# A change to a kernel

A Trainium2 kernel in raw Bass. Each change is traced through the code before it is run; then its result is given, and at the end why.

## The inputs

From the reference program:

~~~python
kernel_name = 'mk_adj_ffn_d2_adj_r2_3c74ca'
~~~

The reference program's inputs, by name, type and shape:

~~~text
x: float32 [128, 64, 128]
adj: int32 [128, 64, 64]
nodemask: float32 [128, 64]
L0_gnn_weight: float32 [3, 128, 128]
L0_gnn_w_ih: float32 [384, 128]
L0_gnn_w_hh: float32 [384, 128]
L0_gnn_b_ih: float32 [384]
L0_gnn_b_hh: float32 [384]
L0_ffn_Wg: float32 [8, 128]
L0_ffn_bg: float32 [8]
L0_ffn_W1: float32 [8, 512, 128]
L0_ffn_b1: float32 [8, 512]
L0_ffn_W2: float32 [8, 128, 512]
L0_ffn_b2: float32 [8, 128]
L1_gnn_W_fwd: float32 [128, 128]
L1_gnn_W_bwd: float32 [128, 128]
L1_gnn_W_loop: float32 [128, 128]
L1_gnn_Wg_fwd: float32 [128, 128]
L1_gnn_Wg_bwd: float32 [128, 128]
L1_gnn_Wg_loop: float32 [128, 128]
L1_gnn_b_fwd: float32 [39, 128]
L1_gnn_b_bwd: float32 [39, 128]
L1_gnn_b_loop: float32 [1, 128]
L1_gnn_bg_fwd: float32 [39, 128]
L1_gnn_bg_bwd: float32 [39, 128]
L1_gnn_bg_loop: float32 [1, 128]
L1_ffn_Wr: float32 [128, 8]
L1_ffn_br: float32 [8]
L1_ffn_ln_g: float32 [8, 128]
L1_ffn_ln_b: float32 [8, 128]
L1_ffn_W1: float32 [8, 128, 512]
L1_ffn_b1: float32 [8, 512]
L1_ffn_W2: float32 [8, 512, 128]
L1_ffn_b2: float32 [8, 128]
~~~

## The kernel

This version passes the check below. Parts that the changes do not touch are left out, as marked.

~~~python
import math
from contextlib import ExitStack
import concourse.bass as bass
from concourse import mybir
F32 = mybir.dt.float32
F16 = mybir.dt.float16
I32 = mybir.dt.int32
ALU = mybir.AluOpType
ACT = mybir.ActivationFunctionType
AX_X = mybir.AxisListType.X
P = 128
NODES = 64
E = 8
HID = 512
CH = HID // P
LAYERS = 3
QUAD = 4
GT = 4
# ... lines 19 to 28 left out
PS = AS * WS
# ... lines 30 to 33 left out
def wait_from(eng, sem, value):
    if not isinstance(value, int) or value > 0:
        eng.wait_ge(sem, value)
# ... lines 37 to 40 left out
def program(nc, ins, out):
    TOK = ins["x"].shape[0] * NODES
    NT = TOK // P
    NG = NT // GT
# ... lines 45 to 51 left out
    with ExitStack() as ctx:
        def sb(name, shape, dt, c=ctx):
            return c.enter_context(nc.sbuf_tensor(name, shape, dt))
# ... lines 55 to 60 left out
        X = sb("X", [P, NT, P], F32)
        ADJ = sb("ADJ", [P, NT, NODES], I32)
        MASK = sb("MASK", [P, NT, P], F16)
# ... lines 64 to 67 left out
        ROWS = ROWS32[:, :, :].bitcast(F16)
        ident = sb("ident", [P, P], F16)
        identf = sb("identf", [P, P], F32)
        before = sb("before", [P, P], F16)
# ... lines 72 to 76 left out
        WHH = sb("WHH", [P, 2, 3 * P], F16)
        WIH = sb("WIH", [P, LAYERS, 2, 3 * P], F16)
# ... lines 79 to 87 left out
        WREL = sb("WREL", [P, 3, 2, 2 * P], F16)
        WGATE = sb("WGATE", [P, 2, 2, E], F16)
        VT = sb("VT", [P, 112], F32)
# ... lines 91 to 93 left out
        S = sb("S", [P, NT, E], F32)
# ... lines 95 to 149 left out
def setup(nc, block, keep, over, ins, k):
    X, ADJ, MASK = k["X"], k["ADJ"], k["MASK"]
    banks, VT, NT, NBLK = k["banks"], k["VT"], k["NT"], k["NBLK"]
    ident, identf = k["ident"], k["identf"]
    with ExitStack() as ctx:
        def sb(name, shape, dt):
            return ctx.enter_context(nc.sbuf_tensor(name, shape, dt))
        def sem(name):
            return keep.enter_context(nc.semaphore(name))
# ... lines 159 to 175 left out
        def _(sp):
# ... lines 177 to 200 left out
            sp.dma_start(X[:, :, :], k["x_v"]).then_inc(x_loaded, 16)
# ... lines 202 to 256 left out
        def _(dve):
# ... lines 258 to 262 left out
            def split(hi, lo, src, scale):
                link(dve.tensor_scalar(hi, src, scale, None, ALU.mult))
                dve.scalar_tensor_tensor(out=lo, in0=src, scalar=scale, in1=hi, op0=ALU.mult, op1=ALU.subtract)
# ... lines 266 to 278 left out
            dve.tensor_scalar(k["gru_b"][:, 3:4], VT[:, k["C_HH"] + 2:k["C_HH"] + 3], PS, None, ALU.mult)
            link(dve.tensor_copy(k["gru_b"][:, 2:3], VT[:, k["C_IH"] + 2:k["C_IH"] + 3]))
            dve.tensor_scalar(k["gru_b"][:, 4:5], k["gru_b"][:, 1:2], -1.0, None, ALU.mult)
            split(k["WGATE"][:, 0, 0, :], k["WGATE"][:, 0, 1, :], VT[:, k["C_WG"]:k["C_WG"] + E], WS)
            split(k["WHH"][:, 0, :], k["WHH"][:, 1, :], flat(ST[:, 3:6, :]), WS)
            for l in range(LAYERS):
                dve.wait_ge(small_ps, 14 + l)
                dve.tensor_copy(prod[:, l, :], banks[l][:, 0:3 * P]).then_inc(small_sb, 1)
            dve.wait_ge(small_sb, 7)
            for l in range(LAYERS):
                split(k["WIH"][:, l, 0, :], k["WIH"][:, l, 1, :], prod[:, l, :], WS)
            for n in range(3):
                dve.wait_ge(small_ps, 17 + n)
                link(dve.tensor_copy(prod[:, 3 + n, P:2 * P], banks[n][:, 0:P]))
                link(dve.tensor_copy(prod[:, 3 + n, 0:P], banks[n][:, P:2 * P]))
                split(k["WREL"][:, n, 0, :], k["WREL"][:, n, 1, :], prod[:, 3 + n, 0:2 * P], WS)
            dve.wait_ge(adj_loaded, 16)
            dve.wait_ge(mask_zero, 1)
            rows = k["revidx"][:, :].rearrange("p (e o) -> p e o", o=1).to_broadcast([P, E, E])
            cols = k["revidx"][:, :].rearrange("p (o e) -> p o e", o=1).to_broadcast([P, E, E])
            dve.tensor_tensor(k["upto"][:, :, :], cols, rows, ALU.is_ge)
            for h in range(2):
                part = slice(h * NODES, (h + 1) * NODES)
                dve.tensor_scalar(MASK[part, :, part], ADJ[part, :, :], 0, None, ALU.not_equal)
def tile_of(buf, t):
    return flat(buf[:, bass.ds(t, 1), :])
def tiles_of(buf, t, n):
    return buf[:, bass.ds(t, n), :]
def passes(pe, out, lhs, rhs, start, stop):
    pe.matmul(out, lhs(0), rhs(0), start=start, stop=False, skip_group_check=True)
    pe.matmul(out, lhs(0), rhs(1), start=False, stop=False, skip_group_check=True)
    return pe.matmul(out, lhs(1), rhs(0), start=False, stop=stop, skip_group_check=True)
def part_norm(dve, k, x_of, st, mv, sems, n, var=None):
    stats_done, aggr_done, var_done = sems[0:3]
    dve.memset(k["hold"][:, :], 0.0)
    for q in range(GT):
        i = dve.bn_stats(st[:, q, :], x_of(q))
    i.then_inc(stats_done, 1)
    dve.wait_ge(stats_done, n)
    dve.memset(k["hold"][:, :], 0.0)
    for q in range(GT):
        i = dve.bn_aggr(mv[:, q, :], st[:, q, :])
    i.then_inc(aggr_done, 1)
    dve.wait_ge(aggr_done, n)
    dve.tensor_scalar(mv[:, :, 1] if var is None else var, mv[:, :, 1], EPS, None, ALU.add).then_inc(var_done, 1)
def root(pool, k, mv, rstd, sems, n, var=None):
    pool.wait_ge(sems[2], n)
    pool.tensor_tensor(rstd[:, :], mv[:, :, 1] if var is None else var, k["mhalf"][:, 0:GT], ALU.pow).then_inc(sems[3], 1)
def finish_norm(dve, x_of, out_of, mv, rstd, sems, n):
    dve.wait_ge(sems[3], n)
    for q in range(GT):
        i = dve.tensor_scalar(out_of(q), x_of(q), mv[:, q, 0:1], rstd[:, q:q + 1], ALU.subtract, ALU.mult)
    i.then_inc(sems[4], 1)
def lo_part(dve, out, src, hi):
    return dve.scalar_tensor_tensor(out=out, in0=src, scalar=AS, in1=hi, op0=ALU.mult, op1=ALU.subtract)
def staggered(eng, n, ring, stages):
    deepest = max(d for d, _ in stages)
    first = -(-(deepest + ring) // ring)
    def step(s, j):
        for d, do in stages:
            if not isinstance(s, int) or 0 <= s - d < n:
                do(s - d, (j - d) % ring)
    for s in range(min(first * ring, n + deepest)):
        step(s, s % ring)
    if first < n // ring:
        with eng.Fori(first, n // ring) as i:
            for j in range(ring):
                step(ring * i + j, j)
    for s in range(max(first, n // ring) * ring, n + deepest):
        step(s, s % ring)
def first_norm(nc, block, keep, over, ins, k):
    X, ROWS, NG, ident, banks = k["X"], k["ROWS"], k["NG"], k["ident"], k["banks"]
    W = (k["W1"], k["W2"])
    PARTS, WIDE = 4, E * HID // 4
    with ExitStack() as ctx:
        def sb(name, shape):
            return [ctx.enter_context(nc.sbuf_tensor(f"n_{name}{p}", shape, F32)) for p in range(2)]
        def sem(name):
            return keep.enter_context(nc.semaphore("n_" + name))
        norm, st, mv, rstd = sb("norm", [P, GT, P]), sb("st", [P, GT, 6]), sb("mv", [P, GT, 2]), sb("rstd", [P, GT])
# ... lines 359 to 364 stand in the diff
        piece = lambda buf, i: buf[:, i % PARTS * WIDE:(i % PARTS + 1) * WIDE]
        @block.sync
        def _(sp):
            sp.dma_start(stage[0][:, :].rearrange("p (n d) -> p n d", d=P),
                         ins["L0_ffn_W1"].rearrange("e (c p) d -> p (e c) d", p=P)).then_inc(loaded[0], 16)
            sp.dma_start(stage[1][:, :].rearrange("p (e h) -> p e h", e=E),
                         ins["L0_ffn_W2"].rearrange("e d h -> d e h")).then_inc(loaded[1], 16)
# ... lines 372 to 381 stand in the diff
                lo_part(dve, rows[:, :, P:2 * P], norm[p][:, :, :], rows[:, :, 0:P]).then_inc(lo, 1)
            def fine(i):
                dve.wait_ge(w_hi, i + 1)
                dve.scalar_tensor_tensor(out=piece(SPL[:, 1, :], i), in0=piece(stage[i // PARTS], i), scalar=WS,
                                         in1=piece(SPL[:, 0, :], i), op0=ALU.mult, op1=ALU.subtract).then_inc(w_lo, 1)
            for s in range(NG + 2):
                if s < NG:
                    stats(s, s % 2)
                if 0 <= s - 2:
                    los(s - 2, s % 2)
                if 0 <= s - 1 < NG:
                    norms(s - 1, (s - 1) % 2)
                if 0 <= s - 6 < 2 * PARTS:
                    fine(s - 6)
# ... lines 396 to 402 stand in the diff
                wait_from(act, w_ps, 2 * (i - PARTS) + 2)
                act.activation(piece(SPL[:, 0, :], i), piece(stage[i // PARTS], i), ACT.Copy, scale=WS).then_inc(w_hi, 1)
            def turned(i):
                for s in range(2):
                    act.wait_ge(w_ps, 2 * i + s + 1)
                    act.activation(piece(W[i // PARTS][:, s, :], i), banks[(2 * i + s) % 8][:, :].bitcast(F16),
                                   ACT.Copy).then_inc(w_sb, 1)
            for g in range(NG):
                his(g, g % 2)
                if 0 <= g - 4 < 2 * PARTS:
                    coarse(g - 4)
                if 0 <= g - 6 < 2 * PARTS:
                    turned(g - 6)
        @block.tensor
        def _(pe):
            for i in range(2 * PARTS):
                for s in range(2):
                    pe.wait_ge((w_hi, w_lo)[s], i + 1)
                    wait_from(pe, w_sb, 2 * i + s - 7)
                    for n in range(8):
                        t = pe.transpose(banks[(2 * i + s) % 8][:, n * 64:(n + 1) * 64].bitcast(F16),
                                         piece(SPL[:, s, :], i)[:, n * P:(n + 1) * P], ident[:, :])
                    t.then_inc(w_ps, 1)
        @block.gpsimd
        def _(pool):
            staggered(pool, NG, 2, [(0, lambda g, p: root(pool, k, mv[p], rstd[p], lns, g + 1))])
class Route:
    def __init__(self, nc, ctx, keep, k, tag, T, room=None):
        def sb(name, shape, dt=F32):
            return ctx.enter_context(nc.sbuf_tensor(tag + "_" + name, shape, dt))
        def sem(name):
            return keep.enter_context(nc.semaphore(tag + "_" + name))
        wide = sb("wide", [P, 6 * T * E]) if room is None else room
        part = lambda a, n: wide[:, a * T * E:(a + n) * T * E]
        pair = lambda a: part(a, 2).rearrange("p (c t e) -> p c t e", c=2, e=E)
        single = lambda a: part(a, 1).rearrange("p (t e) -> p t e", e=E)
        self.tmp, self.hot = pair(0), pair(2)
        self.rest, self.slot = single(4), single(5)
        self.top = [sb(f"top{c}", [P, T]) for c in range(2)]
        self.second, self.gap = sb("second", [P, T]), sb("gap", [P, T])
        self.row = sb("row", [P, 2, T])
        self.both = sb("both", [P, T, E], F16)
        self.chain, self.picked, self.gapped, self.ranked, self.weighed, self.placed = (
            sem(n) for n in ("chain", "picked", "gapped", "ranked", "weighed", "placed"))
        self.links = 0
def tag_of(k, t0, n, word):
    return k["ROWS32"][:, t0:t0 + n, P + word:P + word + 1].bitcast(F32)
def by_tile(a, T):
    return a.rearrange("p (t o) -> p t o", o=1).to_broadcast([P, T, E])
def by_expert(a, T):
    return a.rearrange("p (o e) -> p o e", o=1).to_broadcast([P, T, E])
def linked(dve, R):
    def link(i):
        R.links += 1
        i.then_inc(R.chain, 1)
        dve.wait_ge(R.chain, R.links)
    return link
def first_choice(dve, k, R, t0, T):
    link = linked(dve, R)
    S, revidx = tiles_of(k["S"], t0, T), by_expert(k["revidx"][:, :], T)
    tmp, hot, rest = R.tmp[:, 0, 0:T, :], R.hot[:, 0, 0:T, :], R.rest[:, 0:T, :]
    who = tag_of(k, t0, T, 3)
    link(dve.tensor_reduce(R.top[0][:, 0:T], S, AX_X, ALU.max))
    link(dve.tensor_tensor(tmp, S, by_tile(R.top[0][:, 0:T], T), ALU.is_equal))
    link(dve.tensor_tensor(tmp, tmp, revidx, ALU.mult))
    link(dve.tensor_reduce(who, tmp, AX_X, ALU.max))
    link(dve.tensor_tensor(hot, revidx, who.to_broadcast([P, T, E]), ALU.is_equal))
    link(dve.scalar_tensor_tensor(out=rest, in0=hot, scalar=-BIG, in1=S, op0=ALU.mult, op1=ALU.add))
    link(dve.tensor_reduce(R.top[1][:, 0:T], rest, AX_X, ALU.max))
    dve.tensor_tensor(R.gap[:, 0:T], R.top[0][:, 0:T], R.top[1][:, 0:T], ALU.subtract).then_inc(R.gapped, 1)
def second_choice(dve, k, R, T):
    link = linked(dve, R)
    revidx = by_expert(k["revidx"][:, :], T)
    tmp, hot, rest = R.tmp[:, 1, 0:T, :], R.hot[:, 1, 0:T, :], R.rest[:, 0:T, :]
    link(dve.tensor_tensor(tmp, rest, by_tile(R.top[1][:, 0:T], T), ALU.is_equal))
    link(dve.tensor_tensor(tmp, tmp, revidx, ALU.mult))
    link(dve.tensor_reduce(R.second[:, 0:T], tmp, AX_X, ALU.max))
    link(dve.tensor_tensor(hot, revidx, by_tile(R.second[:, 0:T], T), ALU.is_equal))
    dve.tensor_tensor(R.both[:, 0:T, :], R.hot[:, 0, 0:T, :], hot, ALU.add).then_inc(R.picked, 1)
def weigh(act, k, R, b, t0, T):
    act.wait_ge(R.gapped, b + 1)
    act.activation(k["prob"][:, t0:t0 + T], R.gap[:, 0:T], ACT.Sigmoid, scale=1 / PS)
    act.activation(tag_of(k, t0, T, 1), R.gap[:, 0:T].rearrange("p (t o) -> p t o", o=1), ACT.Sigmoid, scale=-1 / PS)\
# ... lines 486 to 516 left out
        def sb(name, shape):
            return ctx.enter_context(nc.sbuf_tensor(tag + "_" + name, shape, F32))
# ... lines 519 to 608 left out
def gated_graph(nc, block, keep, over, ins, k, sent):
    X, MASK, ROWS, WHH, WIH, ADJ, S = (k[n] for n in ("X", "MASK", "ROWS", "WHH", "WIH", "ADJ", "S"))
# ... lines 611 to 618 left out
    with ExitStack() as ctx:
        def sb(name, shape, dt):
            return ctx.enter_context(nc.sbuf_tensor(name, shape, dt))
        def sem(name):
            return keep.enter_context(nc.semaphore("a_" + name))
# ... lines 624 to 626 left out
        R, Z, Y = ([sb(f"a_{n}{j}", [P, GW], F32) for j in two] for n in ("R", "Z", "Y"))
# ... lines 628 to 630 left out
        norm = [sb(f"a_norm{j}", [P, GT, P], F32) for j in two]
        xT = [sb(f"a_xT{j}", [P, 2, GW], F16) for j in two]
        st, mv = ([sb(f"a_{n}{j}", [P, GT, w], F32) for j in two] for n, w in (("st", 6), ("mv", 2)))
        rstd = [sb(f"a_rstd{j}", [P, GT], F32) for j in two]
# ... lines 635 to 644 left out
        lns = [sem(n) for n in ("stats", "aggr", "var", "rstd", "norm")]
# ... lines 646 to 671 left out
        def _(sp):
# ... lines 673 to 681 left out
            def turn(g):
                sp.wait_ge(s_lo, g + 1)
                wait_from(sp, s_ps, g - 1)
                for q in range(GT):
                    sp.dma_start_transpose(xT[g % 2][:, :, q * P:(q + 1) * P], tile_of(ROWS, GT * g + q)[:, 0:2 * P])\
# ... lines 687 to 703 left out
        def _(pe):
# ... lines 705 to 710 left out
            def aggregate(m, it, l, p):
# ... lines 712 to 714 left out
                for q in range(GT):
                    t = GT * (QUAD * it + p) + q
                    for s in range(2):
                        h = tok[p][:, s, q, :] if l else tile_of(ROWS, t)[:, s * P:(s + 1) * P]
                        i = pe.matmul(AG[:, q * P:(q + 1) * P], h, tile_of(MASK, t),
# ... lines 720 to 729 left out
            def start(g):
                wait_from(pe, begun, g)
                for q in range(GT):
                    for s in range(2):
                        i = pe.matmul(TR[:, q * P:(q + 1) * P], tile_of(ROWS, GT * g + q)[:, s * P:(s + 1) * P],
# ... lines 735 to 746 left out
            def late_turn(p):
# ... lines 748 to 750 left out
                for s in range(2):
                    for q in range(GT):
                        i = pe.transpose(TRh[:, s, q * P:(q + 1) * P],
                                         tile_of(ROWS, GT * g + q)[:, s * P:(s + 1) * P], ident[:, :])
# ... lines 755 to 838 left out
        def _(act):
# ... lines 840 to 851 left out
            def reset(n):
                act.wait_ge(r_ps, n + 1)
                act.activation(R[n % 2][:, :], BR[:, :], ACT.Sigmoid, bias=gru_b[:, 0:1], scale=1 / PS)\
                    .then_inc(r_sb, 1)
            def counter(n):
                act.wait_ge(z_ps, n + 1)
                act.activation(Y[n % 2][:, :], BZ[:, :], ACT.Sigmoid, bias=gru_b[:, 4:5], scale=-1 / PS)\
                    .then_inc(y_sb, 1)
            def update(n):
                act.activation(Z[n % 2][:, :], BZ[:, :], ACT.Sigmoid, bias=gru_b[:, 1:2], scale=1 / PS)\
                    .then_inc(z_sb, 1)
            def new(n):
                act.wait_ge(t2, n + 1)
                act.activation(TT[n % 2][:, :], TT[n % 2][:, :], ACT.Tanh, bias=gru_b[:, 2:3], scale=1 / PS)\
# ... lines 866 to 870 left out
            def his(g):
                act.wait_ge(lns[4], g + 1)
                act.activation(tiles_of(ROWS, GT * g, GT)[:, :, 0:P], norm[g % 2][:, :, :], ACT.Copy, scale=AS)\
# ... lines 874 to 883 left out
            def parts(m):
                for i in pieces_at(m):
# ... lines 886 to 888 left out
                    act.activation(cut[i % 2][:, 0, :], raw[i % 4], ACT.Copy, scale=gain[:, i:i + 1] if i < E else WS)\
# ... lines 890 to 927 left out
        def _(dve):
# ... lines 929 to 931 left out
            def end(g):
                xg = flat(tiles_of(X, GT * g, GT))
# ... lines 934 to 966 left out
            def stats(g):
                dve.wait_ge(x_new, g + 1)
                part_norm(dve, k, lambda q: tile_of(X, GT * g + q), st[g % 2], mv[g % 2], lns, g + 1)
            def norms(g):
                wait_from(dve, s_lo, g - 1)
                finish_norm(dve, lambda q: tile_of(X, GT * g + q), lambda q: norm[g % 2][:, q, :], mv[g % 2],
                            rstd[g % 2], lns, g + 1)
            def los(g):
                dve.wait_ge(s_hi, g + 1)
                rows = tiles_of(ROWS, GT * g, GT)
                lo_part(dve, rows[:, :, P:2 * P], norm[g % 2][:, :, :], rows[:, :, 0:P]).then_inc(s_lo, 1)
# ... lines 978 to 1083 left out
        def _(pool):
            def norm_root(g):
                root(pool, k, mv[g % 2], rstd[g % 2], lns, g + 1)
# ... lines 1087 to 1110 left out
def experts(nc, block, keep, over, k, tag, func, b1_col, b2_col, m, sent, first):
# ... lines 1112 to 1117 left out
    with ExitStack() as ctx:
        def sb(name, shape, dt):
            return ctx.enter_context(nc.sbuf_tensor("e" + tag + name, shape, dt))
        def sem(name):
            return keep.enter_context(nc.semaphore("e" + tag + name))
# ... lines 1123 to 1271 left out
        def _(act):
            def step(b, j, i, v):
                pieces = [(owner_of(act, at), cols) for at, cols in parts(b)]
                wait_from(act, yT_ps, b - RING + 1)
                def hidden(c):
                    act.wait_ge(h_ps, 4 * b + c + 1)
                    wait_from(act, h_lo, 4 * b + c - 3)
                    for e, cols in pieces:
                        t = act.activation(hf[c][:, cols], HB[c][:, cols], func,
                                           bias=VT[:, bass.ds(e * CH + b1_col + c, 1)], scale=1 / PS)
                    t.then_inc(h_f32, 1)
                def hi(c):
                    act.wait_ge(h_f32, 4 * b + c + 1)
                    act.activation(hs[j][:, 0, c, :], hf[c][:, :], ACT.Copy, scale=AS).then_inc(h_hi, 1)
# ... lines 1286 to 1292 left out
        def _(dve):
            def lo(b, j, c):
# ... lines 1295 to 1328 left out
            for c in range(CH):
                lo(0, 0, c)
            late_table(dve, k, B, listed)
            def step(b, j, i, v):
# ... lines 1333 to 1338 left out
                for c in range(CH):
                    if not last(b):
                        lo(b + 1, (j + 1) % RING, c)
# ... lines 1342 to 1350 left out
def mix(dve, k, G, t0, sem_half, sem_full, n):
    xg = flat(tiles_of(k["X"], t0, GT))
# ... lines 1353 to 1369 left out
def relational(nc, block, keep, over, ins, k, sent):
    X, MASK, ADJ, ROWS, WREL, WGATE, S = (k[n] for n in ("X", "MASK", "ADJ", "ROWS", "WREL", "WGATE", "S"))
    ident, banks, NG, NT = k["ident"], k["banks"], k["NG"], k["NT"]
    with ExitStack() as ctx:
        def sb(name, shape, dt):
            return ctx.enter_context(nc.sbuf_tensor("c_" + name, shape, dt))
        def sem(name):
            return keep.enter_context(nc.semaphore("c_" + name))
# ... lines 1378 to 1387 left out
        st, mv = ([[sb(f"{n}{a}{p}", [P, GT, w], F32) for p in two] for a in range(2)] for n, w in (("st", 6), ("mv", 2)))
        var = [sb(f"var{p}", [P, 3 * GT], F32) for p in two]
        rstd = [sb(f"rs{j}", [P, 3 * GT], F32) for j in range(4)]
# ... lines 1391 to 1416 left out
        (rv_set, rows_packed, g_zero, g_clip, g_ps, g_at, g_hg_ps, g_hg, g_bias, g_sum, g_sig, g_val, g_hi, g_ops,
         g_used) = (sem("g_" + n) for n in ("rv", "packed", "zero", "clip", "ps", "at", "hgps", "hg", "bias", "sum",
# ... lines 1419 to 1424 left out
        xs_of = lambda g: (lambda q: tile_of(X, GT * g + q))
# ... lines 1426 to 1433 left out
        def _(pool):
# ... lines 1435 to 1437 left out
            def roots(s):
                lo, hi = 0 if s < NG else GT, 3 * GT if 3 <= s < NG + 3 else GT
# ... lines 1440 to 1443 left out
                if lo < hi:
                    pool.tensor_tensor(rstd[s % 4][:, lo:hi], var[s % 2][:, lo:hi], k["mhalf"][:, lo:hi], ALU.pow)\
# ... lines 1446 to 1475 left out
        def _(pe):
# ... lines 1477 to 1498 left out
            def neighbours(g, p):
                pe.wait_ge(v_lo, g + 1)
                wait_from(pe, rel_sb, g - 1)
                for q in range(GT):
                    for s in range(2):
                        i = pe.matmul(RL[p][:, q * P:(q + 1) * P], tile_of(MASK, GT * g + q), vs[:, s, q, :],
# ... lines 1505 to 1529 left out
            def turn_b(g):
                pe.wait_ge(lo_c, g + 1)
                wait_from(pe, b_sb, g)
                for s in range(2):
                    for q in range(GT):
                        i = pe.transpose(TBh[:, s, q * P:(q + 1) * P],
                                         tile_of(ROWS, GT * g + q)[:, s * P:(s + 1) * P], ident[:, :])
# ... lines 1537 to 1560 left out
        def _(act):
            def relu(g, p):
                act.wait_ge(rel_ps, g + 1)
                wait_from(act, x_rel, g)
                act.activation(flat(rl[:, :, :]), RL[p][:, :], ACT.Relu, scale=1 / WS).then_inc(rel_sb, 1)
            def sig(g, p):
                for v in two:
                    act.wait_ge(v_ps, 2 * g + v + 1)
                    act.activation(sg[p][:, 2 * v:2 * v + 2, :], Vv[v][:, :, 1, :], ACT.Sigmoid, scale=1 / PS)\
                        .then_inc(sg_sb, 1)
            def normed(out, g, scale, shift):
                for q in range(GT):
                    i = act.activation(out[:, q, :], tile_of(X, GT * g + q), ACT.Identity, bias=shift[:, q:q + 1],
                                       scale=scale[:, q:q + 1])
                return i
            def norms_a(g, p):
                act.wait_ge(shifted_a, g + 1)
                normed(norm_a[p], g, rstd[g % 4], shift_a[p]).then_inc(norm_as, 1)
                act.wait_ge(norm_as, g + 1)
                act.activation(flat(tok_a[p][:, 0, :, :]), flat(norm_a[p][:, :, :]), ACT.Copy, scale=AS)\
                    .then_inc(hi_a, 1)
            def norms_c(g, p):
                act.wait_ge(shifted_c, g + 1)
                normed(norm_c, g, rstd[(g + 3) % 4][:, GT:2 * GT], shift_c[p]).then_inc(norm_cs, 1)
                act.wait_ge(norm_cs, g + 1)
                act.activation(tiles_of(ROWS, GT * g, GT)[:, :, 0:P], norm_c[:, :, :], ACT.Copy, scale=AS)\
# ... lines 1587 to 1626 left out
        def _(dve):
            def moments(g, st, mv, stats_done, aggr_done):
# ... lines 1629 to 1634 left out
                for q in range(GT):
                    i = dve.bn_aggr(mv[:, q, :], st[:, q, :])
                i.then_inc(aggr_done, 1)
                dve.wait_ge(aggr_done, g + 1)
            def mixture(g, p):
                dve.wait_ge(gathered[p], 16 * (g - p) + 32)
                mix(dve, k, G[p], GT * g, half, full, g + 1)
                moments(g, st[0][p], mv[0][p], stats_a, aggr_a)
                dve.tensor_scalar(var[p][:, 0:GT], mv[0][p][:, :, 1], EPS, None, ALU.add).then_inc(var_a, 1)
            def shifts_a(g, p):
                dve.wait_ge(rooted, g + 1)
                dve.scalar_tensor_tensor(out=shift_a[p][:, :], in0=mv[0][p][:, :, 0], scalar=-1.0,
                                         in1=rstd[g % 4][:, 0:GT], op0=ALU.mult, op1=ALU.mult).then_inc(shifted_a, 1)
            def shifts_c(g, p):
                once, twice = rstd[(g + 3) % 4][:, 2 * GT:], rstd[(g + 3) % 4][:, GT:2 * GT]
                dve.wait_ge(rooted, g + 4)
                dve.tensor_tensor(back_c[:, :], var[1 - p][:, GT:2 * GT], twice, ALU.mult).then_inc(spread_c, 1)
                dve.scalar_tensor_tensor(out=shift_c[p][:, :], in0=mv[1][p][:, :, 0], scalar=-1.0,
# ... lines 1653 to 1661 left out
            def sums(g, p):
                xg = flat(tiles_of(X, GT * g, GT))
# ... lines 1664 to 1666 left out
                moments(g, st[1][p], mv[1][p], stats_c, aggr_c)
                v = mv[1][p][:, :, 1]
# ... lines 1669 to 1719 left out
            def scores(g):
                dve.wait_ge(score_ps, g + 1)
                sg4 = tiles_of(S, GT * g, GT)
                dve.tensor_tensor(sg4, SC[:, 0:GT * E].rearrange("p (q e) -> p q e", e=E),
                                  rstd[(g + 3) % 4][:, 2 * GT:].rearrange("p (q o) -> p q o", o=1).to_broadcast([P, GT, E]),
# ... lines 1725 to 1764 left out
def combine(nc, k):
    NG, X = k["NG"], k["X"]
    RG = 4
    with ExitStack() as ctx:
        def sem(name):
            return ctx.enter_context(nc.semaphore("d_" + name))
# ... lines 1771 to 1789 left out
        def _(act):
            def group(g):
                act.wait_ge(full, g + 1)
                act.dma_start(k["out_v"][:, bass.ds(GT * g, GT), :], tiles_of(X, GT * g, GT)).then_inc(stored, 16)
# ... lines 1794 to 1814 left out
~~~

## The check

Each version is built for the chip and then run in the instruction-level simulator with its race detector on. The run must end, and the outputs must be finite and agree with the reference within bounds. A version can fail by a data race, a semaphore race, a deadlock, NaN or inf, wrong values, a read of memory that it has not written, or a refusal by the build. The simulator fills memory that was never written with NaN and refuses most reads of bytes that still belong to an earlier tile. The race detector takes semaphore waits and drains, with what follows from them, as order. Queue order serves between TensorE's matmuls and transposes, except in the row-tile case below; on another engine it does not order a compute instruction's write after an earlier compute instruction's read, whatever the distance. It also counts as data races, when nothing orders them, two engines on one PSUM bank and 32-partition quadrant, reads included; two matmuls from different row tiles of one tiling mode into one bank and quadrant; and two Pool instructions in which different Q7 cores both read or both write the same 16 partitions, the cores being counted from each operand's start partition. A wait on an engine's compute instruction covers its earlier compute instructions. Most reads of SBUF or PSUM bytes last written under another tensor's name are refused, padding included.

## Change 1, to the kernel above

~~~diff
--- before.py
+++ after.py
@@ -359,6 +359,8 @@
         stage = sb("stage", [P, E * HID])
         SPL = ctx.enter_context(nc.sbuf_tensor("n_split", [P, 2, E * HID], F16))
         lns = [sem(n) for n in ("stats", "aggr", "var", "rstd", "norm")]
+        shift = sb("shift", [P, GT])
+        shifted, act_norm = sem("shifted"), sem("act_norm")
         hi, lo = sem("hi"), sem("lo")
         loaded = [sem(f"loaded{m}") for m in range(2)]
         w_hi, w_lo, w_ps, w_sb = (sem(n) for n in ("w_hi", "w_lo", "w_ps", "w_sb"))
@@ -372,10 +374,18 @@
         @block.vector
         def _(dve):
             def stats(g, p):
+                if p:
+                    wait_from(dve, act_norm, g // 2)
                 part_norm(dve, k, lambda q: tile_of(X, GT * g + q), st[p], mv[p], lns, g + 1)
             def norms(g, p):
+                if p:
+                    dve.wait_ge(lns[3], g + 1)
+                    dve.scalar_tensor_tensor(out=shift[p][:, :], in0=mv[p][:, :, 0], scalar=-1.0, in1=rstd[p][:, :],
+                                             op0=ALU.mult, op1=ALU.mult).then_inc(shifted, 1)
+                    return
                 wait_from(dve, hi, g - 1)
-                finish_norm(dve, lambda q: tile_of(X, GT * g + q), lambda q: norm[p][:, q, :], mv[p], rstd[p], lns, g + 1)
+                finish_norm(dve, lambda q: tile_of(X, GT * g + q), lambda q: norm[p][:, q, :], mv[p], rstd[p], lns,
+                            g + 1)
             def los(g, p):
                 dve.wait_ge(hi, g + 1)
                 rows = tiles_of(ROWS, GT * g, GT)
@@ -396,7 +406,16 @@
         @block.scalar
         def _(act):
             def his(g, p):
-                act.wait_ge(lns[4], g + 1)
+                if p:
+                    act.wait_ge(shifted, g // 2 + 1)
+                    wait_from(act, lo, g - 1)
+                    for q in range(GT):
+                        i = act.activation(norm[p][:, q, :], tile_of(X, GT * g + q), ACT.Identity,
+                                           bias=shift[p][:, q:q + 1], scale=rstd[p][:, q:q + 1])
+                    i.then_inc(act_norm, 1)
+                    act.wait_ge(act_norm, g // 2 + 1)
+                else:
+                    act.wait_ge(lns[4], g // 2 + 1)
                 act.activation(tiles_of(ROWS, GT * g, GT)[:, :, 0:P], norm[p][:, :, :], ACT.Copy, scale=AS).then_inc(hi, 1)
             def coarse(i):
                 act.wait_ge(loaded[i // PARTS], 16)
~~~

### Trace

1. Hunks in order.
 - Hunk 1 adds `shift` (two fp32 `[P, 4]` SBUF buffers) and the semaphores `shifted` and `act_norm`.
 - Hunk 2, `stats`: for p = 1, Vector waits `act_norm >= g // 2` first. `norms`: for p = 1, Vector waits `lns[3]`, writes `shift[1]` from `mv[1][:, :, 0]` and `rstd[1]`, increments `shifted` and returns. The even path is only re-wrapped.
 - Hunk 3, `his`: odd groups wait `shifted` and `lo`, Scalar writes `norm[1]` from X, increments and waits `act_norm`. Even groups wait `lns[4] >= g // 2 + 1`. The copy to ROWS is kept.

2. Names, legality and space. The local `sb` gives "n_shift0" and "n_shift1", and `shift[0]` is never read. The new operands are SBUF fp32: `mv[1][:, :, 0]` is `[P, 4]` with step 2, `rstd[1]` and `shift[1]` are `[P, 4]`, and all start at partition 0, so the two-quadrant hazard of Vector inputs does not arise. Scalar's `bias` and `scale` are `[P, 1]` slices. The Trainium skill's ScalarE page gives out = func(scale * in + bias) and allows per-partition pointer operands. Growth is a few dozen bytes per partition. Two more semaphores are kept; their total cannot be formed from the printed lines.

3. Count of `lns[4]`. `finish_norm` increments it once per call, now only for even g. After g = 0 it is 1, and `his(0)` waits 0 // 2 + 1 = 1. After g = 2 it is 2 and `his(2)` waits 2. After g = 6 it is 4 and `his(6)` waits 4. The old constant g + 1 would have hung, but the diff replaces it. No other printed user of this local list waits on element 4.

4. Counts of `shifted` and `act_norm`. g = 1 raises `shifted` to 1 and `his(1)` waits 1 // 2 + 1 = 1; g = 3 gives 2 and 2; g = 7 gives 4 and 4. `act_norm` follows the same values, and `his` waits g // 2 + 1 after its own increment. Each semaphore has one incrementing engine, so no other increment can meet a wait.

5. Could the new Vector wait close a cycle? Vector's order at step s is `stats(s)`, `los(s-2)`, `norms(s-1)`, `fine(s-6)`.
 - s = 0: stats 0. s = 1: stats 1 (wait 0 is skipped), norms 0. s = 2: stats 2, los 0 (hi >= 1, from `his(0)`), norms 1 gives `shifted` = 1.
 - s = 3: stats 3 waits `act_norm >= 1`. `his(1)` needs `shifted >= 1`, already given, and lo >= 0, which is skipped. Then los 1 needs hi >= 2, and norms 2 needs hi >= 1.
 - s = 5: stats 5 waits `act_norm >= 2`. `his(3)` needs `shifted >= 2` (norms 3 at s = 4) and lo >= 2 (los 1 at s = 3). Both are earlier on Vector.
 In general `stats(g)` needs `his(g-2)`, whose needs are `norms(g-2)` at s = g-1 and `los(g-4)` at s = g-2.

6. Weight work sits between the `his` calls. Does it hold Scalar up? Before `his(7)` Scalar runs `turned(0)` at g = 6, which needs `w_ps >= 2`. Tensor needs `w_lo >= 1`, from `fine(0)` at Vector s = 6. Vector blocks on `his(7)` only at s = 9 (`stats(9)`, `act_norm >= 4`), when fine 2 has already been issued. `fine(0)` needs `coarse(0)` at Scalar g = 4, and `his(4)` precedes that with `lns[4] >= 3`, from norms 4 at s = 5. `coarse(4)` at g = 8 needs w_ps >= 2, met by the same fine. Tensor at i = 4 needs w_sb >= 1, from `turned(0)`. The same offsets hold up to i = 7. No cycle.

7. The tail. At s = NG Vector does los NG-2 and norms NG-1. For odd NG-1 it waits `lns[3] >= NG`, which Pool's last root gives. `his(NG-1)` needs lo >= NG-2, from los NG-3 at s = NG-1. At s = NG+1, los NG-1 waits hi >= NG. Closed.

8. Who orders Scalar's read of `rstd[1]`? Pool writes it and increments `lns[3]`; Vector waits g + 1, reads it and increments `shifted`; Scalar waits `shifted`. For the overwrite at g = 3, Pool waits var_done of `stats(3)`, whose instruction follows Vector's `act_norm >= 1`. That increment is on the fourth activation, and a wait covers the earlier three. The group 1 reads are done.

9. Does `shift[1]` at g = 3 overtake Scalar's bias reads of g = 1? `norms(3)` at s = 4 follows the wait in `stats(3)` at s = 3. Closed.

10. `mv[1]`: the Vector `bn_aggr` of g = 3 overwrites what Vector's own `scalar_tensor_tensor` of g = 1 read, and queue order does not serve there. The chain is that instruction -> `shifted` -> Scalar -> `act_norm` -> Vector's wait at `stats(3)`. It orders the pair. Pool's read of `mv[1][:, :, 1]` was already waited for through `lns[3]`. The mean column is complete by the aggr_done wait, and the EPS addition touches column 1 only.

11. `norm[1]` has a new writer. Earlier readers are `los(g-2)` on Vector and the copy in `his(g-2)` on Scalar itself. `wait_from(act, lo, g - 1)` at g = 3 asks lo >= 2, which is los 1. That `los` had waited hi >= 2, so the copy of `his(1)` had completed too. Both reads are ordered. The read after write in the copy is covered by `act.wait_ge(act_norm, g // 2 + 1)`, which also answers the stale-read danger between two dependent Scalar instructions. `los(g)` waits hi >= g + 1, set by that copy.

12. `norm[0]` on the even path: Vector's `los(g-2)` reads it and `norms(g)` rewrites it. The chain that ran through `lns[4]` of group g-1 is gone. Does anything replace it? `los(0)` at s = 2 precedes norms 1's increment of `shifted`; `his(1)` waits on it and raises hi to 2; los 1 at s = 3 waits hi >= 2 before norms 2. The stats_done wait of `stats(3)` lies between as well. The read in `his(g-2)` is covered by `wait_from(dve, hi, g - 1)`.

13. X is now read by Scalar. Nothing printed in this phase writes X, and Scalar comes after Vector's `bn_stats` of the same tiles through `shifted`. The phase-end lines are not printed, but the last Scalar reads of X precede the `hi` copy, which `los` waits for.

14. Values: x * rstd - mean * rstd equals (x - mean) * rstd apart from fp32 rounding. The sign is right: `scalar=-1.0` times mean times rstd. Identity is exact filler in the activation tables (1 ULP budget), while `ACT.Copy` with AS still makes the high part. The low part comes from the same `norm[1]`, so the split stays consistent. The added rounding is of fp32 size; a near-tie in routing is a small residual risk.

15. Weighing: no race, wrong count or cycle was found. The riskiest new access is Scalar's write of `norm[1]` over data both engines read, closed by `wait_from(act, lo, g - 1)`. Next is the rewrite of `rstd[1]` and `mv[1]`, closed by the `act_norm` wait in `stats`. The forecast is a pass.

Verdict before the run: it passes the check (chance of passing: 91 in 100).

### Result

The version passed the check. It also gave the right result on a Trainium2 chip.

## Why change 1 passed

A near version failed with a data race:

~~~text
RaceCondition: Single-core race (core 0)
WRITE(n_rstd1) without proper synchronization with prior op READ(n_rstd1) which is Activation instruction #3, but this WRITE is only synchronized with Activation instructions through #2.
Prior Instruction I-593 : ACT Activation wait:S[n_shifted]>=1 out=[dt.float32@n_norm1_set:[[512, 128], [1, 128]]] in=[dt.float32@X_set+512:[[8192, 128], [1, 128]], dt.float32@n_shift1_set:[[4, 128], [1, 1]], dt.float32@n_rstd1_set:[[4, 128], [1, 1]], 0] func=ActivationFunctionType.Identity 
[cut]
~~~

From that version to this one:

~~~diff
--- before.py
+++ after.py
@@ -375,4 +375,6 @@
         def _(dve):
             def stats(g, p):
+                if p:
+                    wait_from(dve, act_norm, g // 2)
                 part_norm(dve, k, lambda q: tile_of(X, GT * g + q), st[p], mv[p], lns, g + 1)
             def norms(g, p):
~~~

For odd groups Scalar now reads `rstd[p]` as its `scale`, so Pool's rewrite two groups later must wait for Scalar. `root` waits only on `sems[2]`, which Vector raises at the end of `part_norm`.

At s = 3 Vector runs `stats(3)` before `los(1)`. The `hi >= 2` wait in `los(1)`, which would cover group 1's activations, therefore comes too late for Pool. Before `stats(3)`, Vector's latest wait on Scalar is `hi >= 1`, in `los(0)`.

The line `wait_from(dve, act_norm, g // 2)` asks for 1 at g = 3. That increment sits on the fourth activation of group 1, so `var_done`, and through it Pool's `ALU.pow` into `rstd[1]`, follows all four reads.

The near version lacks exactly this wait. Its message names a WRITE of `n_rstd1` against I-593, an Identity activation reading `n_rstd1` and `X_set+512`. Offset 512 is tile 4, the first of group 1. The writer's id is not printed; it is likely `root` for group 3. "Only synchronized with Activation instructions through #2" fits a last wait on `hi >= 1`. The check's rule on semaphore order decides the case, and the message confirms it.

The trace in hindsight. Step 8 decided it: it follows Pool's rewrite at g = 3 back through var_done to `act_norm >= 1` and the fourth activation, the pair that the near version leaves open.

Steps 9 and 10 rest on the new wait, but other lines also order those pairs: `los(1)` waits `hi >= 2` before `norms(3)`, and the stats_done wait of `stats(3)` covers Vector's group 1 read of `mv[1]`. Only `rstd[1]` depends on the new wait.

The result settles the doubts left in steps 2, 13 and 14: the semaphore total, the unprinted end of the phase, and rounding near a routing tie.

To carry over. When a second engine becomes the last reader of a double-buffered value, trace the rewriting engine's wait back to that reader's completion, and check that the wait stands before the increment releasing the rewrite, not merely later in the same loop step.
